# A change to a kernel

A Trainium2 kernel in raw Bass. Each change is traced through the code before it is run; then its result is given, and at the end why.

## The inputs

The reference program's inputs, by name, type and shape:

~~~text
x: float32 [6250, 96]
src: int32 [100000]
dst: int32 [100000]
edge_attr_96: float32 [100000, 96]
L0_gnn_W_edge: float32 [96, 96]
L0_gnn_b_edge: float32 [96]
L0_gnn_eps: float32 []
L0_gnn_W1: float32 [96, 96]
L0_gnn_b1: float32 [96]
L0_gnn_W2: float32 [96, 96]
L0_gnn_b2: float32 [96]
L1_gnn_W_sd: float32 [96, 96]
L1_gnn_b_sd: float32 [96]
L1_gnn_W_ds: float32 [96, 96]
L1_gnn_b_ds: float32 [96]
~~~

## The kernel

This version passes the check below. Parts that the changes do not touch are left out, as marked.

~~~python
from contextlib import ExitStack
import concourse.bass as bass
from concourse import mybir
F32, F16, I32 = mybir.dt.float32, mybir.dt.float16, mybir.dt.int32
ALU, ACT, AX = mybir.AluOpType, mybir.ActivationFunctionType, mybir.AxisListType
N, E, D = 6250, 100000, 96
P = 128
B = 125
NB = N // B
HT = 8
CH = -(-E // (2 * HT * P))
# ... lines 12 to 18 stand in the diff
GC = -(-NG // P)
GW = G * NB
PAIRS = 25
STRIPS = NG // (2 * PAIRS)
SW = 2 * B
STEP = 8
NEAR = (TT * P - P) // STEP + 1
SCALE = 1024.0
EPS = 1e-5
def bank(ps, name, dt=F32):
    return ps(name, [P, 512 if dt == F32 else 1024], dt)
def hold(eng, carrier, sem, value):
    eng.wait_ge(sem, value)
    eng.sem_inc(carrier, 1)
def norm_buffers(sb, tag):
    return [sb(f"{tag}_{n}", [B, NB, w], F32) for n, w in (("stats", 6), ("mv", 2), ("var", 1), ("inv", 1), ("off", 1), ("tmp", 1))]
def statistics(nc, dve, link, norm, X, k, b0, nb, s_sq):
    stats, mv, var = norm[:3]
    for b in range(b0, b0 + nb):
        last = nc.vector.bn_stats(stats[:, b, :], X[:, b, :])
    link(last)
    for b in range(b0, b0 + nb):
        last = nc.vector.bn_aggr(mv[:, b, :], stats[:, b, :])
    link(last)
    nc.vector.tensor_scalar(var[:, b0:b0 + nb, 0], mv[:, b0:b0 + nb, 1], EPS, None, ALU.add).then_inc(s_sq, 1)
def inverse_root(nc, dve, link, norm, k, b0, nb, s_sr, s_nm):
    _, mv, var, inv, off, tmp = norm
    v, i, o, t = (a[:, b0:b0 + nb, 0] for a in (var, inv, off, tmp))
    dve.wait_ge(s_sr, k + 1)
    link(nc.vector.reciprocal(i, i))
    link(nc.vector.tensor_tensor(t, i, i, ALU.mult))
    link(nc.vector.tensor_tensor(t, t, v, ALU.mult))
    link(nc.vector.tensor_scalar(t, t, -0.5, 1.5, ALU.mult, ALU.add))
    link(nc.vector.tensor_tensor(i, i, t, ALU.mult))
    nc.vector.scalar_tensor_tensor(out=o, in0=mv[:, b0:b0 + nb, 0], scalar=-1.0, in1=i, op0=ALU.mult, op1=ALU.mult).then_inc(s_nm, 1)
def root(nc, act, norm, k, b0, nb, s_sq, s_sr):
    act.wait_ge(s_sq, k + 1)
    nc.scalar.activation(norm[3][:, b0:b0 + nb, 0], norm[2][:, b0:b0 + nb, 0], ACT.Sqrt).then_inc(s_sr, 1)
def apply_norm(nc, act, norm, X, k, b0, nb, s_nm, s_ap):
    act.wait_ge(s_nm, k + 1)
    for b in range(b0, b0 + nb):
        last = nc.scalar.activation(X[:, b, :], X[:, b, :], ACT.Identity, bias=norm[4][:, b, :], scale=norm[3][:, b, :])
    last.then_inc(s_ap, 1)
def gnn(nc, x, xT, dst_t, near, dst_et, src_et, src_gather, eaT, weT, w1T, b1, w2T, eps, wsdT, wdsT, bsd, bds, out):
    nc.disable_value_cache = True
    whole = ExitStack()
    def sb_in(scope):
        return lambda name, shape, dt: scope.enter_context(nc.sbuf_tensor(name, shape, dt))
    def ps_in(scope):
        return lambda name, shape, dt: scope.enter_context(nc.psum_tensor(name, shape, dt))
    def sem(name):
        return whole.enter_context(nc.semaphore(name))
    with whole:
        sb = sb_in(whole)
        carrier = {e: sem(f"carrier_{e}") for e in ("pool", "dve")}
        acc = sb("acc", [P, max(ACCW, NB * 2 * D)], F32)
        X = sb("X", [B, NB, D], F32)
        rounds = sb("rounds", [1, 2], I32)
        nidx = sb("nidx", [P, GC], I32)
        thr = sb("thr", [P, 2, GC], F32)
        mask = sb("mask", [P, GC], F32)
        tile_f = sb("tile_f", [P, 2, GC], F32)
        tile_i = sb("tile_i", [P, 2, GC], I32)
        ruler = sb("ruler", [P, 2, P], F32)
        ones = sb("ones", [P, P], F32)
        rnf = sb("rnf", [1, 2], F32)
        rni = sb("rni", [1, 2], I32)
        iota16 = sb("iota16", [P, B], F16)
        keytab = sb("keytab", [P, GW], F16)
        ident = sb("ident", [P, P], F32)
        ident16 = sb("ident16", [P, P], F16)
        odeg = sb("odeg", [B, NB], F32)
        ideg = sb("ideg", [B, NB], F32)
        scl = sb("scl", [B, 2, NB], F32)
        coef = sb("coef", [B, 2, NB], F32)
        bias = [sb(f"bias{k}", [B, D], F32) for k in range(2)]
        layer0 = ExitStack()
        sb = sb_in(layer0)
        dloc = sb("dloc", [P, TILES], F32)
# ... lines 98 to 104 stand in the diff
        cols = sb("cols", [P, 2 * TC], F32)
        row = sb("row", [P, 2 * TC, P], F32)
        up_i = sb("up_i", [P, TT], I32)
        up = sb("up", [P, TT], F32)
        down = sb("down", [P, TT], F32)
        reach = [sb(f"reach{k}", [P, TT], F32) for k in range(2)]
        thr_i = sb("thr_i", [P, GC], I32)
        ends = sb("ends", [P, 2, GC], F32)
        we = sb("we", [D + 1, D], F32)
        ea = [sb(f"ea{h}", [D + 1, HT * P], F32) for h in range(2)]
        idx = [sb(f"idx{h}", [P, HT], I32) for h in range(2)]
        msg = [sb(f"msg{k}", [P, 4, D + 1], F32) for k in range(4)]
        s_we, s_one = sem("s_we"), sem("s_one")
        X_BLOCKS = 10
        s_x2 = [sem(f"s_x2{b}") for b in range(0, NB, X_BLOCKS)]
        ea_in = [sem(f"ea_in{h}") for h in range(2)]
        idx_in = [sem(f"idx_in{h}") for h in range(2)]
        xg_in = [sem(f"xg_in{k}") for k in range(4)]
        def load_sources(sp, h, i):
            sp.dma_start(idx[h][:, :], src_gather[bass.ds(i * 2 + h, 1), :, :].rearrange("a p t -> (a p) t")).then_inc(idx_in[h], 16)
        def load_attributes(sp, h, i):
            sp.dma_start(ea[h][0:D, :], eaT[:, bass.ds(i * (2 * HT * P) + h * HT * P, HT * P)]).then_inc(ea_in[h], 16)
        def gather_sources(k):
            h, q = divmod(k, 2)
            for j in range(4):
                nc.gpsimd.indirect_dma_start(out=msg[k][:, j, 0:D], out_offset=None, in_=x[:, :],
                                             in_offset=bass.IndirectOffsetOnAxis(ap=idx[h][:, 4 * q + j:4 * q + j + 1], axis=0)
                                             ).then_inc(xg_in[k], 16)
        tmin = row[:, 0:TC, :].rearrange("p c t -> p (c t)")
        tmax = row[:, TC:2 * TC, :].rearrange("p c t -> p (c t)")
        def high(dve, link, s, q):
            link(nc.vector.tensor_scalar(q, s, 8389.0, None, ALU.mult))
            link(nc.vector.tensor_scalar(q, q, 20, None, ALU.arith_shift_right))
        def rows(dve, link, k0, k1, s_wide, s_row, pr):
            for k in range(k0, k1):
                if k - k0 >= 4:
                    dve.wait_ge(s_row, k - k0 - 3)
                nc.vector.tensor_scalar(wide[:, k % 4, :], ones[:, :], cols[:, k:k + 1], None, ALU.mult).then_inc(s_wide, 1)
            for n, k in enumerate(range(k0, k1, 4)):
                m = min(4, k1 - k)
                dve.wait_ge(s_row, k - k0 + m)
                link(nc.vector.tensor_copy(row[:, k:k + m, :], pr[n][:, 0:m, :]))
        def row_products(pe, k0, k1, s_wide, s_row, pr):
            for k in range(k0, k1):
                pe.wait_ge(s_wide, k - k0 + 1)
                nc.tensor.matmul(pr[(k - k0) // 4][:, (k - k0) % 4, :], wide[:, k % 4, :], ident[:, :],
                                 start=True, stop=True).then_inc(s_row, 1)
        with ExitStack() as scope:
            sb, ps = sb_in(scope), ps_in(scope)
            dei = sb("dei", [P, TILES], I32)
            sei = sb("sei", [P, TILES], I32)
            key_i = sb("key_i", [P, GW], I32)
            zero = sb("zero", [P, 1], F32)
            s_zero = sem("s_zero")
            epsc = sb("epsc", [D, 1], F32)
            eps1 = sb("eps1", [D, 1], F32)
            pr = [ps(f"pr{i}", [P, 4, P], F32) for i in range(4)]
            s_di, s_dei, s_sei, s_x, s_eps, s_b = sem("s_di"), sem("s_dei"), sem("s_sei"), sem("s_x"), sem("s_eps"), sem("s_b")
            s_const, s_id, s_wide, s_row, s_v, s_e1, s_acc = (sem("s_const"), sem("s_id"), sem("s_wide"), sem("s_row"),
                                                              sem("s_v"), sem("s_e1"), sem("s_acc"))
            block = scope.enter_context(nc.Block())
            @block.sync
            def _(sp):
                for h in range(2):
                    load_sources(sp, h, 0)
                sp.dma_start(di[:, :].rearrange("p (c e) -> p c e", c=TC), dst_t.rearrange("(c p) e -> p c e", p=P)).then_inc(s_di, 16)
                sp.dma_start(sei[:, :], src_et).then_inc(s_sei, 16)
                sp.dma_start(dei[:, :], dst_et).then_inc(s_dei, 16)
                sp.dma_start(we[:, :], weT).then_inc(s_we, 16)
                sp.dma_start(epsc[:, :], eps.broadcast_to([D, 1])).then_inc(s_eps, 16)
                sp.dma_start(acc[0:D, 0:N], xT).then_inc(s_x, 16)
                sp.dma_start(bias[0][:, :], bsd.broadcast_to([B, D])).then_inc(s_b, 16)
                sp.dma_start(bias[1][:, :], bds.broadcast_to([B, D])).then_inc(s_b, 16)
                for h in range(2):
                    load_attributes(sp, h, 0)
                sp.wait_ge(s_b, 32)
            @block.gpsimd
            def _(pool):
                nc.gpsimd.memset(ident[:, :], 0.0).then_inc(s_id, 1)
                nc.gpsimd.memset(ident16[:, :], 0.0).then_inc(s_id, 1)
                nc.gpsimd.memset(ones[:, :], 1.0).then_inc(s_const, 1)
                pool.wait_ge(s_id, 2)
                for m in (ident, ident16):
                    nc.gpsimd.affine_select(out=m[:, :], in_=m[:, :], compare_op=ALU.not_equal, fill=1.0, base=0,
                                            pattern=[[-1, P]], channel_multiplier=1).then_inc(s_id, 1)
                nc.gpsimd.iota(up_i[:, :], pattern=[[1, TT]], base=0, channel_multiplier=0).then_inc(s_const, 1)
                nc.gpsimd.iota(thr_i[:, :], pattern=[[G * P, GC]], base=0, channel_multiplier=G).then_inc(s_const, 1)
                nc.gpsimd.iota(key_i[:, :], pattern=[[1, NB], [NB, G]], base=1, channel_multiplier=0).then_inc(s_const, 1)
                for k in range(4):
                    if k % 2 == 0:
                        pool.wait_ge(idx_in[k // 2], 16)
                    gather_sources(k)
            @block.tensor
            def _(pe):
                pe.wait_ge(s_id, 4)
                row_products(pe, 0, 2 * TC, s_wide, s_row, pr)
            @block.scalar
            def _(act):
                act.wait_ge(s_zero, 1)
                nc.scalar.activation(acc[D:D + 1, 0:ACCW], zero[D:D + 1, :].broadcast_to([1, ACCW]), ACT.Copy)
                act.wait_ge(s_eps, 16)
                nc.scalar.activation(eps1[:, :], epsc[:, :], ACT.Copy, bias=1.0).then_inc(s_e1, 1)
                act.wait_ge(s_e1, 1)
                act.wait_ge(s_x, 16)
                nc.scalar.activation(acc[0:D, 0:N], acc[0:D, 0:N], ACT.Copy, scale=eps1[:, :]).then_inc(s_acc, 1)
            @block.vector
            def _(dve):
                made = [0]
                def link(ins):
                    made[0] += 1
                    ins.then_inc(s_v, 1)
                    dve.wait_ge(s_v, made[0])
                nc.vector.memset(acc[0:D, N:ACCW], 0.0)
                nc.vector.memset(zero[:, :], 0.0).then_inc(s_zero, 1)
                for h in range(2):
                    nc.vector.memset(ea[h][D:D + 1, :], 1.0).then_inc(s_one, 1)
                for k in range(4):
                    nc.vector.memset(msg[k][:, :, D:D + 1], 1.0)
                dve.wait_ge(s_di, 16)
                for k, op in enumerate((ALU.min, ALU.max)):
                    link(nc.vector.tensor_reduce(cols[:, k * TC:(k + 1) * TC], di[:, :].rearrange("p (c e) -> p c e", c=TC), AX.X, op))
                dve.wait_ge(s_const, 1)
                rows(dve, link, 0, 2 * TC, s_wide, s_row, pr)
                dve.wait_ge(s_sei, 16)
                q = qi[:, :]
                high(dve, link, sei[:, :], q)
# ... lines 231 to 238 stand in the diff
                nc.vector.tensor_copy(keytab[:, :], key_i[:, :])
                nc.vector.tensor_copy(thr[:, 0, :], thr_i[:, :])
                nc.vector.tensor_scalar(thr[:, 1, :], thr_i[:, :], float(G - 1), None, ALU.add)
# ... lines 242 to 251 stand in the diff
            sb, ps = sb_in(scope), ps_in(scope)
            win = [sb(f"win{q}", [P, 4, W], F32) for q in range(2)]
# ... lines 254 to 260 stand in the diff
            sum_done = [sem(f"sum_done{q}") for q in range(2)]
            relu_done = [sem(f"relu_done{q}") for q in range(2)]
            hot_done = [sem(f"hot_done{q}") for q in range(2)]
            seg_done = [sem(f"seg_done{q}") for q in range(2)]
            added, s_rnd = sem("added"), sem("s_rnd")
            block = scope.enter_context(nc.Block())
            def count(eng):
                return eng.value_load(rounds[0:1, 0:1], min_val=1, max_val=N)
            def quarter(n, h):
                return n * 2 + (h + 1 + CREDIT)
            @block.sync
            def _(sp):
                def step(r, i):
                    n = sp.snap(r * CH + i)
                    for h in range(2):
                        for q in range(2):
                            sp.wait_ge(xg_in[2 * h + q], n * 64)
                        load_sources(sp, h, i)
                        sp.wait_ge(prod_done[1], quarter(n - 1, h))
                        load_attributes(sp, h, i)
                rnds = count(sp)
                with sp.Fori(0, rnds) as r:
                    with sp.Fori(1, CH) as i:
                        step(r, i)
                    with sp.If(sp.snap(rnds - r - 1)):
                        step(sp.snap(r + 1), 0)
            @block.gpsimd
            def _(pool):
                def step(r, i):
                    n = pool.snap(r * CH + i)
                    for h in range(2):
                        hold(pool, carrier["pool"], idx_in[h], n * 16 + 16)
                        for q in range(2):
                            hold(pool, carrier["pool"], seg_done[q], quarter(n - 1, h))
                            gather_sources(2 * h + q)
                rnds = count(pool)
                with pool.Fori(0, rnds) as r:
                    with pool.Fori(1, CH) as i:
                        step(r, i)
                    with pool.If(pool.snap(rnds - r - 1)):
                        step(pool.snap(r + 1), 0)
            @block.tensor
            def _(pe):
                for s in prod_done + seg_done:
                    pe.sem_inc(s, CREDIT)
                pe.wait_ge(s_we, 16)
                pe.wait_ge(s_one, 2)
                with pe.Fori(0, count(pe)) as r:
                    with pe.Fori(0, CH) as i:
                        n = pe.snap(r * CH + i)
                        def products(k):
                            h, q = divmod(k, 2)
                            if q == 0:
                                pe.wait_ge(ea_in[h], n * 16 + 16)
                            for j in range(4):
                                t = 4 * q + j
                                last = nc.tensor.matmul(pm[q][:, j, :], ea[h][:, t * P:(t + 1) * P], we[:, :], start=True, stop=True)
                            last.then_inc(prod_done[q], 1)
                        def segments(k):
                            h, q = divmod(k, 2)
# ... lines 321 to 327 stand in the diff
                            last.then_inc(seg_done[q], 1)
                        products(0)
                        for k in range(1, 4):
                            products(k)
                            segments(k - 1)
                        segments(3)
            @block.scalar
            def _(act):
                for s in relu_done:
                    act.sem_inc(s, CREDIT)
                with act.Fori(0, count(act)) as r:
                    with act.Fori(0, CH) as i:
                        n = act.snap(r * CH + i)
                        for k in range(4):
                            act.wait_ge(sum_done[k % 2], quarter(n, k // 2))
                            nc.scalar.activation(msg[k][:, :, 0:D], msg[k][:, :, 0:D], ACT.Relu).then_inc(relu_done[k % 2], 1)
            @block.vector
# ... lines 345 to 354 stand in the diff
                        for table, ruler, hot, w in ((dloc, iotaw, win, W), (lo_et, iota16, lo1, B), (hi_et, iota16, hi1, NB)):
                            last = nc.vector.tensor_tensor(
                                hot[q][:, :, :], ruler[:, 0:w].unsqueeze(1).broadcast_to([P, 4, w]),
                                table[:, bass.ds(t0, 4)].unsqueeze(2).broadcast_to([P, 4, w]), ALU.is_equal)
                        last.then_inc(hot_done[q], 1)
                    def add_source(k):
                        dve.wait_ge(prod_done[k % 2], quarter(n, k // 2))
                        dve.wait_ge(xg_in[k], n * 64 + 64)
                        nc.vector.tensor_tensor(msg[k][:, :, 0:D], msg[k][:, :, 0:D], pm[k % 2][:, :, :], ALU.add).then_inc(sum_done[k % 2], 1)
# ... lines 364 to 376 stand in the diff
                        onehots(k)
                        add_source(k)
                        accumulate(k - 1)
                        if beside and k == 2:
                            beside()
                    accumulate(3)
                with dve.Fori(0, count(dve)) as r:
                    EV = 3 + 4 * GC
                    nc.vector.memset(odeg[:, :], 0.0).then_inc(s_rnd, 1)
                    hold(dve, carrier["dve"], s_rnd, r * EV + 1)
                    with dve.Fori(0, GC) as c:
                        v = r * EV + c * 4
                        def ends_part(part):
                            e, pick = divmod(part, 2)
                            tiles, op, ruler = ((tmax, ALU.is_ge, down), (tmin, ALU.is_le, up))[e]
                            if pick:
                                hold(dve, carrier["dve"], s_rnd, v + (2 * e + 2))
                                nc.vector.tensor_reduce(ends[:, e, bass.ds(c, 1)], reach[e][:, :], AX.X, ALU.max).then_inc(s_rnd, 1)
                            else:
                                nc.vector.scalar_tensor_tensor(out=reach[e][:, :], in0=tiles, scalar=thr[:, e, bass.ds(c, 1)], in1=ruler[:, :],
                                                               op0=op, op1=ALU.mult).then_inc(s_rnd, 1)
                        for part in range(4):
                            steps(r, dve.snap(c * 4 + part), lambda: ends_part(part))
                        hold(dve, carrier["dve"], s_rnd, v + 5)
                    done = [4 * GC + 1]
                    def link(ins):
                        done[0] += 1
                        ins.then_inc(s_rnd, 1)
                        dve.wait_ge(s_rnd, r * EV + done[0])
                    with dve.Fori(4 * GC, CH) as i:
                        steps(r, i)
                    link(nc.vector.tensor_scalar(dloc[:, :], dloc[:, :], float(W), None, ALU.subtract))
                    nc.vector.tensor_scalar(first[:, :], first[:, :], float(W), float(N), ALU.add, ALU.min).then_inc(s_rnd, 1)
                    done[0] += 1
                    hold(dve, carrier["dve"], s_rnd, r * EV + done[0])
                    assert done[0] == EV, (done, EV)
        with ExitStack() as scope:
            ps = ps_in(scope)
            pdeg = bank(ps, "pdeg")
            t_v, t_deg, t_sq, t_din = sem("t_v"), sem("t_deg"), sem("t_sq"), sem("t_din")
            deg_rows = layer0.enter_context(nc.sbuf_tensor("deg_rows", [NB, B], F32))
            dg = layer0.enter_context(nc.sbuf_tensor("dg", [B, 2, NB], F32))
            dmax = layer0.enter_context(nc.sbuf_tensor("dmax", [B, 2, NB], F32))
            droot = layer0.enter_context(nc.sbuf_tensor("droot", [B, 2, NB], F32))
            dtmp = layer0.enter_context(nc.sbuf_tensor("dtmp", [B, 2, NB], F32))
            block = scope.enter_context(nc.Block())
            @block.sync
            def _(sp):
                sp.dma_start(deg_rows[:, :], acc[D:D + 1, 0:N].rearrange("o (b p) -> o b p", p=B)).then_inc(t_din, 16)
            @block.tensor
            def _(pe):
                pe.wait_ge(t_din, 16)
                nc.tensor.transpose(pdeg[0:B, 0:NB], deg_rows[:, :], ident[0:NB, 0:NB]).then_inc(t_deg, 1)
            @block.scalar
            def _(act):
                act.wait_ge(t_sq, 1)
                nc.scalar.activation(droot[:, :, :], dmax[:, :, :], ACT.Sqrt).then_inc(t_sq, 1)
            @block.vector
            def _(dve):
                made = [0]
                def link(ins):
                    made[0] += 1
                    ins.then_inc(t_v, 1)
                    dve.wait_ge(t_v, made[0])
                link(nc.vector.tensor_scalar(tile_f[:, 0, :], ends[:, 0, :], -1.0, float(TT), ALU.mult, ALU.add))
                link(nc.vector.tensor_scalar(tile_f[:, 0, :], tile_f[:, 0, :], float(TT - 1), None, ALU.min))
                link(nc.vector.tensor_scalar(tile_f[:, 1, :], ends[:, 1, :], -1.0, 0.0, ALU.add, ALU.max))
                for e in range(2):
                    nc.vector.tensor_copy(tile_i[:, e, :], tile_f[:, e, :])
                dve.wait_ge(t_deg, 1)
                link(nc.vector.tensor_copy(ideg[:, :], pdeg[0:B, 0:NB]))
                for k, deg in enumerate((odeg, ideg)):
                    link(nc.vector.tensor_scalar(dg[:, k, :], deg[:, :], 1.0, None, ALU.min))
                    link(nc.vector.tensor_scalar(dmax[:, k, :], deg[:, :], 1.0, None, ALU.max))
                dve.sem_inc(t_sq, 1)
                dve.wait_ge(t_sq, 2)
                link(nc.vector.reciprocal(droot[:, :, :], droot[:, :, :]))
                link(nc.vector.tensor_tensor(dtmp[:, :, :], droot[:, :, :], droot[:, :, :], ALU.mult))
                link(nc.vector.tensor_tensor(dtmp[:, :, :], dtmp[:, :, :], dmax[:, :, :], ALU.mult))
                link(nc.vector.tensor_scalar(dtmp[:, :, :], dtmp[:, :, :], -0.5, 1.5, ALU.mult, ALU.add))
# ... lines 457 to 460 left out
                link(nc.vector.tensor_tensor(bias[0][:, :], bias[0][:, :], bias[1][:, :], ALU.add))
                link(nc.vector.tensor_scalar(bias[0][:, :], bias[0][:, :], 0.5, None, ALU.mult))
        layer0.close()
        edges = whole.enter_context(nc.sbuf_tensor("edges", [P, GC, 2, P], I32))
        near_in = sem("near_in")
        def gather_near(pool):
            for c in range(GC):
                nc.gpsimd.indirect_dma_start(out=edges[:, c, :, :].rearrange("p d e -> p (d e)"), out_offset=None, in_=near[:, :],
                                             in_offset=bass.IndirectOffsetOnAxis(ap=nidx[:, c:c + 1], axis=0)).then_inc(near_in, 16)
        yz = [whole.enter_context(nc.sbuf_tensor(f"yz{k}", [B, NB, 2 * D], F16)) for k in range(2)]
        chunks = [(c, min(4, NB - c)) for c in range(0, NB, 4)]
        with ExitStack() as scope:
            sb, ps = sb_in(scope), ps_in(scope)
# ... lines 474 to 482 left out
            tile_dst = sb("tile_dst", [P, 2, GC, P], I32)
            hits = sb("hits", [P, GC, P], F32)
            edge = sb("edge", [P, 2, GC], F32)
            reach = sb("reach", [P, 1], F32)
            reach_w = sb("reach_w", [P, P], F32)
            ph_bank = bank(ps, "ph")
            ph = ph_bank[0:D, 0:CW]
            po = [bank(ps, f"po{k}")[0:B, :].rearrange("p (j f) -> p j f", j=4) for k in range(2)]
            pxt = bank(ps, "pxt")[0:D, 0:CW]
            pp = [ps(f"pp{k}", [P, 2, 512], F32)[0:B, :, 0:4 * D].rearrange("p a (j d f) -> p a j d f", j=2, d=2) for k in range(2)]
# ... lines 493 to 501 left out
            def _(sp):
# ... lines 503 to 508 left out
                for b in range(0, NB, X_BLOCKS):
                    sp.dma_start(X[:, b:b + X_BLOCKS, :], xb[:, b:b + X_BLOCKS, :]).then_inc(s_x2[b // X_BLOCKS], 16)
                sp.wait_ge(s_w, 80)
            @block.gpsimd
            def _(pool):
                for e in range(2):
                    for c in range(GC):
                        nc.gpsimd.indirect_dma_start(out=tile_dst[:, e, c, :], out_offset=None, in_=dst_t[:, :],
                                                     in_offset=bass.IndirectOffsetOnAxis(ap=tile_i[:, e, c:c + 1], axis=0)).then_inc(t_in[e], 16)
                for k, (b0, nb) in enumerate(chunks):
# ... lines 519 to 522 left out
                    xb = X[:, b0:b0 + nb, :]
                    nc.gpsimd.tensor_tensor(xb, xb, bias[0][:, :].unsqueeze(1).broadcast_to([B, nb, D]), ALU.add)
                    for d in range(2):
                        pool.wait_ge(s_hi, 2 * k + d + 1)
                        nc.gpsimd.tensor_tensor(yz[d][:, b0:b0 + nb, D:2 * D], ts[k % 4][:, d, 0:nb, :], yz[d][:, b0:b0 + nb, 0:D],
                                                ALU.subtract).then_inc(s_lo, 1)
            @block.tensor
            def _(pe):
                pe.wait_ge(s_w, 80)
                pe.wait_ge(s_on, 2)
                def up_product(k):
# ... lines 534 to 536 left out
                    nc.tensor.matmul(ph[:, 0:nb * B], w1[:, :], acc[0:D, b0 * B:(b0 + nb) * B], start=True, stop=True).then_inc(s_h, 1)
# ... lines 538 to 544 left out
                def turn(k):
# ... lines 546 to 549 left out
                    for j in range(nb):
                        last = nc.tensor.transpose(pxt[:, j * B:(j + 1) * B], X[:, b0 + j, :], ident[0:B, 0:B])
# ... lines 552 to 576 left out
            def _(act):
# ... lines 578 to 597 left out
                for k, (b0, nb) in enumerate(chunks):
# ... lines 599 to 605 left out
                    apply_norm(nc, act, norm, X, k, b0, nb, s_nm, s_ap)
# ... lines 607 to 612 left out
            def _(dve):
                made = [0]
                def link(ins):
                    made[0] += 1
                    ins.then_inc(s_v3, 1)
                    dve.wait_ge(s_v3, made[0])
                def scaled(k):
# ... lines 620 to 623 left out
                    for d in range(2):
                        nc.vector.tensor_tensor(ts[k % 4][:, d, 0:nb, :].rearrange("p (a j) f -> p a j f", j=2), pp[k % 2][:, 0:nb // 2, :, d, :],
                                                scl[:, d, b0:b0 + nb].rearrange("p (a j) -> p a j", j=2).unsqueeze(3).broadcast_to([B, nb // 2, 2, D]),
                                                ALU.mult).then_inc(s_ts, 1)
                def search(part):
                    if part < 2:
                        e, op = part, (ALU.is_ge, ALU.is_le)[part]
                        dve.wait_ge(t_in[e], 16 * GC)
                        link(nc.vector.tensor_tensor(hits[:, :, :], tile_dst[:, e, :, :], thr[:, e, :].unsqueeze(2).broadcast_to([P, GC, P]), op))
                        link(nc.vector.tensor_tensor(hits[:, :, :], hits[:, :, :], ruler[:, e, :].unsqueeze(1).broadcast_to([P, GC, P]), ALU.mult))
                        link(nc.vector.tensor_reduce(edge[:, e, :], hits[:, :, :], AX.X, ALU.max))
                        return
                    link(nc.vector.tensor_scalar(tile_f[:, :, :], tile_f[:, :, :], float(P), None, ALU.mult))
                    link(nc.vector.scalar_tensor_tensor(out=edge[:, 0, :], in0=tile_f[:, 0, :], scalar=float(P), in1=edge[:, 0, :],
                                                        op0=ALU.add, op1=ALU.subtract))
                    link(nc.vector.tensor_tensor(edge[:, 1, :], tile_f[:, 1, :], edge[:, 1, :], ALU.add))
# ... lines 640 to 643 left out
                    link(nc.vector.scalar_tensor_tensor(out=edge[:, 1, :], in0=nidx[:, :], scalar=-float(STEP), in1=edge[:, 1, :],
                                                        op0=ALU.mult, op1=ALU.add))
                    link(nc.vector.tensor_tensor(edge[:, 1, :], edge[:, 1, :], mask[:, :], ALU.mult))
                    link(nc.vector.tensor_reduce(reach[:, :], edge[:, 1, :], AX.X, ALU.max))
                    nc.vector.tensor_scalar(reach_w[:, :], ones[:, :], reach[:, :], None, ALU.mult).then_inc(t_reach, 1)
                for k in range(2):
                    nc.vector.memset(h1[k][D:D + 1, :], 1.0).then_inc(s_on, 1)
                for k, (b0, nb) in enumerate(chunks):
                    dve.wait_ge(s_o, k + 1)
                    dve.wait_ge(s_x2[(b0 + nb - 1) // X_BLOCKS], 16)
                    xb = X[:, b0:b0 + nb, :]
                    nc.vector.tensor_tensor(xb, xb, po[k % 2][:, 0:nb, 0:D], ALU.add).then_inc(s_oa, 1)
                    dve.wait_ge(s_oa, k + 1)
                    statistics(nc, dve, link, norm, X, k, b0, nb, s_sq)
# ... lines 658 to 663 left out
                link(nc.vector.tensor_reduce(rnf[:, 1:2], ph_bank[0:1, 0:P], AX.X, ALU.max))
                link(nc.vector.tensor_scalar(rni[:, 1:2], rnf[:, 1:2], float(P - 1), float(P), ALU.add, ALU.max))
# ... lines 666 to 669 left out
        agg = acc[0:B, 0:NB * 2 * D].rearrange("p (b f) -> p b f", b=NB)
# ... lines 671 to 673 left out
        with ExitStack() as scope:
            sb, ps = sb_in(scope), ps_in(scope)
            T = [sb(f"T{k}", [B, NB, SW], F16) for k in range(2)]
            qn = sb("qn", [P, GC, P], I32)
# ... lines 678 to 687 left out
            pt_bank = [bank(ps, f"pt{k}") for k in range(2)]
            pt = [b[0:B, 0:2 * GW].rearrange("p (g n) -> p g n", g=2) for b in pt_bank]
            px = [bank(ps, f"px{k}", F16)[0:B, 0:4 * P].rearrange("p (b h s) -> p b h s", b=2, h=2) for k in range(2)]
            pg = [bank(ps, f"pg{k}") for k in range(2)]
            pl_both = ps("pl", [P, 2, 512], F32)
# ... lines 693 to 709 left out
            added = sem("c_added")
# ... lines 711 to 735 left out
            def _(pool):
# ... lines 737 to 739 left out
                with pool.Fori(0, count(pool)) as r:
                    def step(b, u, k):
# ... lines 742 to 744 left out
                        hold(pool, carrier["pool"], staged, r * (2 * STRIPS) + (b * 2 + 2))
                        for p in range(PAIRS):
                            hold(pool, carrier["pool"], built, done(b_at + (p - RING)))
                            nc.gpsimd.tensor_scalar(LO[p % RING][:, 1, :], iota16[:, :], los[k][:, 2 * p + 1:2 * p + 2],
                                                    None, ALU.is_equal).then_inc(pool_hot, 1)
                            if p == PAIRS // 2:
                                lag = 1 if isinstance(b, int) and b == 0 else 2
                                hold(pool, carrier["pool"], summed, done(r * RP + (b * PAIRS - lag * PAIRS + PAIRS - 1)))
                                nc.gpsimd.tensor_copy(yst[k][:, :, :], y[:, bass.ds(b * 2, 2), :]).then_inc(y_in, 1)
                    strips(pool, step)
                    hold(pool, carrier["pool"], keyed, r + 1)
                    gather_near(pool)
                    hold(pool, carrier["pool"], near_in, r * (16 * GC) + 32 * GC)
            @block.tensor
            def _(pe):
                for s in (built, turned, summed, at_done):
                    pe.sem_inc(s, START)
                with pe.Fori(0, count(pe)) as r:
                    pe.wait_ge(keyed, r + 1)
                    pe.wait_ge(added, done(r * RP - 1))
# ... lines 765 to 771 left out
                    def step(b, u, k):
# ... lines 773 to 778 left out
                        def sum_slot(p):
# ... lines 780 to 782 left out
                            pe.wait_ge(added, done(u_at + (p - before(p))))
# ... lines 784 to 848 left out
            def _(dve):
                for s in (hot, added, at_kept):
                    dve.sem_inc(s, START)
                STEPS = 6
                with dve.Fori(0, count(dve)) as r:
                    v = [0]
                    def link(ins):
                        v[0] += 1
                        ins.then_inc(g_v, 1)
                        dve.wait_ge(g_v, r * STEPS + v[0])
                    dst_e, src_e = edges[:, :, 0, :], edges[:, :, 1, :]
                    dve.wait_ge(near_in, r * (16 * GC) + 16 * GC)
                    nc.vector.tensor_tensor(keyf[:, :, :], dst_e, thr[:, 0, :].unsqueeze(2).broadcast_to([P, GC, P]), ALU.subtract)
                    high(dve, link, src_e, qn[:, :, :])
                    nc.vector.scalar_tensor_tensor(out=lof[:, :, :], in0=qn[:, :, :], scalar=-float(B), in1=src_e, op0=ALU.mult, op1=ALU.add)
                    link(nc.vector.scalar_tensor_tensor(out=keyf[:, :, :], in0=keyf[:, :, :], scalar=float(NB), in1=qn[:, :, :],
                                                        op0=ALU.mult, op1=ALU.add))
                    link(nc.vector.tensor_scalar(keyf[:, :, :], keyf[:, :, :], 1.0, 0.0, ALU.add, ALU.max))
                    link(nc.vector.tensor_scalar(keyf[:, :, :], keyf[:, :, :], float(GW + 1), None, ALU.min))
                    link(nc.vector.tensor_scalar(nidx[:, :], nidx[:, :], float(P // STEP), float(NEAR - 1), ALU.add, ALU.min))
                    dve.sem_inc(keyed, 1)
                    dve.wait_ge(g_zero, 1)
                    hold(dve, carrier["dve"], tabled, r * len(turns) + len(turns))
                    def stage(b, k):
                        for table, strip in ((keyt, keys), (lot, los)):
                            nc.vector.tensor_copy(strip[k][:, :], table[:, bass.ds(b * (2 * PAIRS), 2 * PAIRS)]).then_inc(staged, 1)
                        hold(dve, carrier["dve"], staged, r * (2 * STRIPS) + (b * 2 + 2))
# ... lines 876 to 882 left out
                    def step(b, u, k):
# ... lines 884 to 892 left out
                        def add_slot(p):
                            dve.wait_ge(summed, done(u_at + p))
                            dve.wait_ge(added, done(u_at + (p - PAIRS)))
                            a = agg[:, 2 * p:2 * p + 2, :]
                            nc.vector.tensor_tensor(a, a, pg[p % 2][0:B, 0:4 * D].rearrange("p (h f) -> p h f", h=2), ALU.add).then_inc(added, 1)
# ... lines 898 to 906 left out
                        if u is not None:
# ... lines 908 to 911 left out
                            for part in range(2):
                                for blk in range(2):
                                    a = X[:, bass.ds(u * 2 + blk, 1), :].rearrange("p b f -> p (b f)")
                                    last = nc.vector.scalar_tensor_tensor(out=a, in0=cz[:, blk, part * D:(part + 1) * D], scalar=coef[:, 1, bass.ds(u * 2 + blk, 1)],
                                                                          in1=a, op0=ALU.mult, op1=ALU.add)
                                if part == 0:
                                    last.then_inc(at_half, 1)
                                    hold(dve, carrier["dve"], at_half, r * STRIPS + (u + 1))
# ... lines 920 to 922 left out
        with ExitStack() as scope:
            sb, ps = sb_in(scope), ps_in(scope)
# ... lines 925 to 930 left out
            def _(sp):
                ob = out.rearrange("(b p) f -> p b f", p=B)
                for k, (b0, nb) in enumerate(wide_chunks):
                    sp.wait_ge(f_ap, k + 1)
                    sp.dma_start(ob[:, b0:b0 + nb, :], X[:, b0:b0 + nb, :]).then_inc(f_out, 16)
                sp.wait_ge(f_out, 16 * len(wide_chunks))
            @block.gpsimd
            def _(pool):
                for b0, nb in wide_chunks:
                    a = agg[:, b0:b0 + nb, 0:D]
                    nc.gpsimd.tensor_tensor(a, a, agg[:, b0:b0 + nb, D:2 * D], ALU.add).then_inc(f_h, 1)
            @block.scalar
            def _(act):
                for k, (b0, nb) in enumerate(wide_chunks):
                    root(nc, act, norm, k, b0, nb, f_sq, f_sr)
                    apply_norm(nc, act, norm, X, k, b0, nb, f_nm, f_ap)
            @block.vector
            def _(dve):
                made = [0]
                def link(ins):
                    made[0] += 1
                    ins.then_inc(f_v, 1)
                    dve.wait_ge(f_v, made[0])
                for k, (b0, nb) in enumerate(wide_chunks):
                    dve.wait_ge(f_h, k + 1)
                    for b in range(b0, b0 + nb):
                        last = nc.vector.scalar_tensor_tensor(out=X[:, b, :], in0=agg[:, b, 0:D], scalar=coef[:, 0, b:b + 1],
                                                              in1=X[:, b, :], op0=ALU.mult, op1=ALU.add)
                    last.then_inc(f_a, 1)
                    dve.wait_ge(f_a, k + 1)
                    statistics(nc, dve, link, norm, X, k, b0, nb, f_sq)
# ... lines 962 to 965 left out
def kernel(x, src, dst, edge_attr_96, L0_gnn_W_edge, L0_gnn_b_edge, L0_gnn_eps, L0_gnn_W1, L0_gnn_b1, L0_gnn_W2, L0_gnn_b2,
# ... lines 967 to 976 left out
    def by_edge(a):
        return np.ascontiguousarray(padded(a, N, TILES * P).reshape(TILES, P).T)
# ... lines 979 to 981 left out
    ea = np.zeros((D, TILES * P), np.float32)
    ea[:, :E] = np.asarray(edge_attr_96).T
    arrays = {
# ... lines 985 to 989 left out
        "src_gather": np.ascontiguousarray(padded(src, 0, TILES * P).reshape(2 * CH, HT, P).transpose(0, 2, 1)),
# ... lines 991 to 1007 left out
~~~

## The check

Each version is built for the chip and then run in the instruction-level simulator with its race detector on. The run must end, and the outputs must be finite and agree with the reference within bounds. A version can fail by a data race, a semaphore race, a deadlock, NaN or inf, wrong values, a read of memory that it has not written, or a refusal by the build. The simulator fills memory that was never written with NaN and refuses most reads of bytes that still belong to an earlier tile.

## Change 1, to the kernel above

~~~diff
--- before.py
+++ after.py
@@ -12,7 +12,7 @@
 TILES = 2 * HT * CH
 TC = -(-TILES // P)
 TT = TC * P
-W = 32
+W = 64
 ACCW = N + W + 6
 G = 5
 NG = N // G
@@ -98,7 +98,9 @@
         hi_et = sb("hi_et", [P, TILES], F16)
         lo_et = sb("lo_et", [P, TILES], F16)
         iotaw = sb("iotaw", [P, W], F32)
-        first = sb("first", [1, TILES], I32)
+        first = sb("first", [1, TILES // 4], I32)
+        qmin = sb("qmin", [P, TILES // 4], F32)
+        qmax = sb("qmax", [1, TILES // 4], F32)
         di = sb("di", [P, TT], I32)
         qi = sb("qi", [P, TILES], I32)
         wide = sb("wide", [P, 4, P], F32)
@@ -231,8 +233,11 @@
                 nc.vector.tensor_copy(hi_et[:, :], q)
                 nc.vector.scalar_tensor_tensor(out=lo_et[:, :], in0=q, scalar=-float(B), in1=sei[:, :], op0=ALU.mult, op1=ALU.add)
                 dve.wait_ge(s_dei, 16)
-                nc.vector.tensor_tensor(dloc[:, :], dei[:, :], tmin[:, 0:TILES], ALU.subtract)
-                nc.vector.tensor_copy(first[:, :], tmin[0:1, 0:TILES])
+                link(nc.vector.tensor_reduce(qmin[:, :], tmin[:, 0:TILES].rearrange("p (q j) -> p q j", j=4), AX.X, ALU.min))
+                link(nc.vector.tensor_reduce(qmax[:, :], tmax[0:1, 0:TILES].rearrange("p (q j) -> p q j", j=4), AX.X, ALU.max))
+                nc.vector.tensor_tensor(dloc[:, :].rearrange("p (q j) -> p q j", j=4), dei[:, :].rearrange("p (q j) -> p q j", j=4),
+                                        qmin[:, :].unsqueeze(2).broadcast_to([P, TILES // 4, 4]), ALU.subtract)
+                nc.vector.tensor_copy(first[:, :], qmin[0:1, :])
                 dve.wait_ge(s_const, 4)
                 nc.vector.tensor_copy(iota16[:, :], up_i[:, 0:B])
                 nc.vector.tensor_copy(iotaw[:, :], up_i[:, 0:W])
@@ -242,10 +247,10 @@
                 nc.vector.tensor_scalar(mask[:, :], thr_i[:, :], float(N), None, ALU.is_lt)
                 nc.vector.tensor_scalar(down[:, :], up_i[:, :], -1.0, float(TT), ALU.mult, ALU.add)
                 nc.vector.tensor_scalar(up[:, :], up_i[:, :], 1.0, None, ALU.add)
-                link(nc.vector.tensor_tensor(reach[0][0:1, :], tmax[0:1, :], tmin[0:1, :], ALU.subtract))
+                link(nc.vector.tensor_tensor(qmax[:, :], qmax[:, :], qmin[0:1, :], ALU.subtract))
                 nc.vector.tensor_copy(ruler[:, 0, :], down[:, TT - P:TT])
                 nc.vector.tensor_copy(ruler[:, 1, :], up[:, 0:P])
-                link(nc.vector.tensor_reduce(rnf[:, 0:1], reach[0][0:1, :], AX.X, ALU.max))
+                link(nc.vector.tensor_reduce(rnf[:, 0:1], qmax[:, :], AX.X, ALU.max))
                 link(nc.vector.tensor_scalar(rni[:, 0:1], rnf[:, 0:1], float(W), None, ALU.add))
                 link(nc.vector.tensor_scalar(rounds[:, 0:1], rni[:, 0:1], W.bit_length() - 1, None, ALU.arith_shift_right))
         with ExitStack() as scope:
@@ -254,7 +259,7 @@
             lo1 = [sb(f"lo1{q}", [P, 4, B], F16) for q in range(2)]
             hi1 = [sb(f"hi1{q}", [P, 4, NB], F16) for q in range(2)]
             pm = [bank(ps, f"pm{q}")[:, 0:4 * D].rearrange("p (j f) -> p j f", j=4) for q in range(2)]
-            pw = [bank(ps, f"pw{q}")[0:D + 1, 0:4 * W].rearrange("p (j w) -> p j w", j=4) for q in range(2)]
+            pw = [bank(ps, f"pw{q}")[0:D + 1, 0:W] for q in range(2)]
             pd = [bank(ps, f"pd{h}")[0:B, 0:NB] for h in range(2)]
             CREDIT = 2
             prod_done = [sem(f"prod_done{q}") for q in range(2)]
@@ -321,7 +326,7 @@
                             pe.wait_ge(relu_done[q], quarter(n, h))
                             pe.wait_ge(hot_done[q], quarter(n, h))
                             for j in range(4):
-                                nc.tensor.matmul(pw[q][:, j, :], msg[k][:, j, :], win[q][:, j, :], start=True, stop=True)
+                                nc.tensor.matmul(pw[q], msg[k][:, j, :], win[q][:, j, :], start=(j == 0), stop=(j == 3))
                             for j in range(4):
                                 last = nc.tensor.matmul(pd[h][:, :], lo1[q][:, j, :], hi1[q][:, j, :],
                                                         start=(q == 0 and j == 0), stop=(q == 1 and j == 3))
@@ -345,10 +350,10 @@
             def _(dve):
                 for s in sum_done + hot_done:
                     dve.sem_inc(s, CREDIT)
-                regs = [dve.alloc_register(f"first_node{k}") for k in range(2 * HT)]
+                regs = [dve.alloc_register(f"first_node{k}") for k in range(4)]
                 def steps(r, i, beside=None):
                     n = dve.snap(r * CH + i)
-                    dve.load(regs, first[0:1, bass.ds(i * (2 * HT), 2 * HT)])
+                    dve.load(regs, first[0:1, bass.ds(i * 4, 4)])
                     node = [dve.snap(g, min_val=0, max_val=N) for g in regs]
                     def onehots(k):
                         t0, q = i * (2 * HT) + 4 * k, k % 2
@@ -364,13 +369,12 @@
                     def accumulate(k):
                         h, q = divmod(k, 2)
                         dve.wait_ge(seg_done[q], quarter(n, h))
-                        for j in range(4):
-                            a = acc[0:D + 1, bass.ds(node[4 * k + j], W)]
-                            nc.vector.tensor_tensor(a, a, pw[q][:, j, :], ALU.add).then_inc(added, 1)
-                            hold(dve, carrier["dve"], added, n * 18 + (4 * k + j + 1 + h))
+                        a = acc[0:D + 1, bass.ds(node[k], W)]
+                        nc.vector.tensor_tensor(a, a, pw[q], ALU.add).then_inc(added, 1)
+                        hold(dve, carrier["dve"], added, n * 6 + (k + 1 + h))
                         if q:
                             nc.vector.tensor_tensor(odeg[:, :], odeg[:, :], pd[h][:, :], ALU.add).then_inc(added, 1)
-                            hold(dve, carrier["dve"], added, n * 18 + 9 * (h + 1))
+                            hold(dve, carrier["dve"], added, n * 6 + 3 * (h + 1))
                     onehots(0)
                     add_source(0)
                     for k in range(1, 4):
~~~

### Trace

1. The diff, hunk by hunk.
 - `W` goes 32 to 64, which moves `ACCW`, `iotaw`, `win` and the pw width.
 - `first` shrinks to `[1, TILES // 4]` and `qmin` `[P, TILES // 4]` and `qmax` `[1, TILES // 4]` are new, all in layer0.
 - The preparation reduces tmin and tmax over groups of four tiles, makes `dloc` relative to `qmin`, and copies `first` from `qmin[0:1, :]`.
 - The round count comes from `qmax - qmin` instead of per-tile values in `reach[0]`.
 - `pw[q]` becomes a 2-D `[D+1, W]` view of its bank.
 - Four window matmuls become one accumulation group.
 - Registers drop from 16 to 4, and the load takes `bass.ds(i * 4, 4)`.
 - `accumulate` adds once per k, and the `added` counts use 6 per step in place of 18.

2. Sizes. CH = ceil(100000 / 2048) = 49, TILES = 16*49 = 784, TC = 7, TT = 896 and TILES // 4 = 196 exactly. ACCW = 6250 + 64 + 6 = 6320. `acc` has max(6320, 50*192 = 9600) columns, so it does not grow. In the loop scope `win` adds 2*512 bytes, `iotaw` adds 128, `qmin` and `qmax` add 784 each, and `first` gives back 2352. The net is +368 bytes per partition, which is small. Before the loop scope opens, the change is negative.

3. Who writes `qmin` and `qmax` before use? `tmin` and `tmax` are views of `row`, whose copies are each linked in `rows`. Each row product is `wide.T @ ident`, so every partition holds the same 128 tile values. Partition 0 is therefore valid for `qmax`, and all 128 are valid for `qmin`. The view of `tmin[:, 0:TILES]` as `p (q j)` is 784 = 196*4 contiguous columns. Reduction along X leaves [P,196], which matches the output, and the free axis is legal on VectorE.

4. Same-engine hazards on these. The Trainium skill's Vector engine page says that the DRAIN after every DVE op does not make a read after write on that engine safe. Both new reductions are inside `link`, which increments `s_v` and waits for `made[0]`. The subtraction into `dloc` and the copy into `first` come after both waits. `dei` is covered by `dve.wait_ge(s_dei, 16)`. The in-place `qmax` subtraction is linked before the reduction into `rnf`, and that one is linked before `rni`. Do the ruler copies still see `down` and `up`? Both are written before the linked `qmax` subtraction on the same queue, so its wait also stands between them and the ruler copies, as the old linked subtraction did.

5. Shapes and dtypes of the new subtraction. `dloc` and `dei` are viewed as [128,196,4], and `qmin` is broadcast to the same. An int32 input with an fp32 input gives fp32. Values reach 6250 at most, far below 2^24, so the arithmetic is exact. All operands start at partition 0, so no quadrant mismatch arises.

6. Does the quad base match what a step uses? In `onehots(k)`, `t0 = i*16 + 4*k` is tile 4*(4i+k), so it is quad 4i+k. Step i loads `first[4i .. 4i+3]` and `accumulate(k)` uses `node[k]`, the same quad. Step 0 loads entries 0..3, step 24 loads 96..99, and step 48 loads 192..195, the last of 196. On the product side, `msg[k]` with h, q covers tiles 8h+4q = 4k. The four tiles of a group all use that one base.

7. Are enough rounds run? An offset s needs floor(s/64)+1 rounds. The code forms (max + 64) >> 6 with `W.bit_length() - 1` = 6, which is that number. After each round `dloc` loses 64 and `first` gains 64, clamped to N. A clamp can only occur once the window start has passed N. From there, real destinations below N have negative `dloc` and match nothing. Padding destinations of N land on column N or beyond the real nodes.
 The last quad, tiles 780..783, holds real edges and padding. Its minimum comes from the real ones, and padding falls at offset 6250 minus that minimum, thus on column 6250. Only columns 0:N are read afterwards, as in `acc[D:D + 1, 0:N]`.

8. Bounds and initialisation. The highest window is 6250..6313. Rows 0..95 are zeroed in N:ACCW = 6250:6320 and row 96 over 0:ACCW. Both cover it, so the read-modify-write meets no unwritten column. `iotaw` copies `up_i[:, 0:64]` from 896 columns.

9. PSUM. Does the accumulation group clash with another? `pw[q]` sits alone in its bank; 64 fp32 are 256 bytes of 2 KiB. The Trainium skill's PSUM page says that `first_mm` clears the bits of the bank over the written quadrants, and that later matmuls add where the bit is set. Here j=0 starts and j=1..3 add on the same 97 partitions and 64 columns. The `pd[h]` group, open across q=0 and q=1, lies in another bank, so the start at q=1 for pw[1] does not clear it. Products go to the pm banks. The group sums four partial windows, which equals the four former adds when the base is shared.

10. May PE overwrite `pw[q]` while it is read? `segments(2)` waits `hot_done[0]` at quarter(n, 1) = 2n+4. That increment is on `onehots(2)`, issued after `accumulate(0)` in the k=1 trip. `accumulate(0)` ends in a hold on `added`, so the read of pw[0] has completed. For the next step, `onehots(0)` and then `onehots(1)` come after `accumulate(3)` and its odeg add with its hold. The removed per-j holds leave one hold per add, which still separates overlapping windows of adjacent quads.

11. `added` values. n=0: k=0 gives 1, k=1 gives 2, odeg 3, k=2 gives 2+1+1 = 4, k=3 gives 5, odeg 3*2 = 6. At n=1 the base is 6 and the first hold is 7. At n=48 it runs 289..294, and round 1 starts at n=49 with base 294. Waits and increments agree exactly, and only VectorE increments this semaphore in the printed lines; the later block uses `c_added`.

12. Reload of `first`. Its update at round end is followed by a hold at `r * EV + done[0]` before the next `dve.load`. EV is untouched, since `steps` never counted in `s_rnd`. `reach` is still written for all its columns by `ends_part` before each reduction. Operand `a` is [97,64] and `pw[q]` [97,64], with one PSUM input, which is legal.

13. Weighing. No fault was found. The riskiest new access is the read-modify-write of `acc[0:D + 1, bass.ds(node[k], W)]` from a group accumulated in `pw[q]`. It is closed by the wait on `seg_done[q]` and by `hold(dve, carrier["dve"], added, n * 6 + (k + 1 + h))`. The remaining doubt is a use of `W` or the old `first` in unprinted lines. The forecast is that the version passes.

Verdict before the run: it passes the check (chance of passing: 90 in 100).

### Result

The version passed the check.

## Why change 1 passed

A near version failed with a data race:

~~~text
RaceCondition: Single-core race (core 0)
READ(qmax) without proper synchronization with prior op WRITE(qmax) which is DVE instruction #34, but this READ is only synchronized with DVE instructions through #33.
Prior Instruction I-232 : DVE TensorReduce wait:S[s_v]>=9 out=[dt.float32@qmax_set:[[196, 1], [1, 196]]] in=[dt.float32@row_set+896:[[1792, 1], [4, 196], [1, 4]]] op=AluOpType.max axis=AxisListType.X 
Current Instruction I-244 : DVE TensorTensor out=[dt.float32@qmax_set:[[196, 1], [1, 196]]] in=[dt.float32@qmax_set:[[196, 1], [1, 196]], dt.float32@qmin_set:[[196, 1], [1, 196]]] op=AluOpType.subtract  update:S[s_v]++1
~~~

From that version to this one:

~~~diff
--- before.py
+++ after.py
@@ -235,5 +235,5 @@
                 dve.wait_ge(s_dei, 16)
                 link(nc.vector.tensor_reduce(qmin[:, :], tmin[:, 0:TILES].rearrange("p (q j) -> p q j", j=4), AX.X, ALU.min))
-                nc.vector.tensor_reduce(qmax[:, :], tmax[0:1, 0:TILES].rearrange("p (q j) -> p q j", j=4), AX.X, ALU.max)
+                link(nc.vector.tensor_reduce(qmax[:, :], tmax[0:1, 0:TILES].rearrange("p (q j) -> p q j", j=4), AX.X, ALU.max))
                 nc.vector.tensor_tensor(dloc[:, :].rearrange("p (q j) -> p q j", j=4), dei[:, :].rearrange("p (q j) -> p q j", j=4),
                                         qmin[:, :].unsqueeze(2).broadcast_to([P, TILES // 4, 4]), ALU.subtract)
~~~

The easiest place to break is the new `qmax` chain on VectorE. `link(nc.vector.tensor_reduce(qmax[:, :], ...))` writes it. Later `link(nc.vector.tensor_tensor(qmax[:, :], qmax[:, :], qmin[0:1, :], ALU.subtract))` reads it. No `link` stands between those two, and the one wait there, on `s_const`, says nothing of a VectorE write. So only the `link` on the reduction orders the pair.

The near version had a plain `tensor_reduce` there. Its message names this pair: I-232 writes `qmax`, and I-244 reads it synchronized only through DVE instruction #33, while the write is #34. The `s_v` wait for 9 on I-232 is the wait of the `qmin` link: 2 reductions into `cols`, 4 row copies, 2 links in `high`, then `qmin`. The restored link adds an increment and a wait for 10, before `dloc` and everything after it.

The deciding rule is the checker's, shown by the message: queue order on one engine does not order a write with a later read. The Vector engine page agrees that the DRAIN after every DVE op does not make such a read safe. It also reports that one intervening DVE op removed the measured stale read, and several stand between here, so the near version's effect on a chip is unclear and not run.

The trace in hindsight. The forecast was right. Step 4 decided it: it places both new reductions inside `link`, ahead of `dloc` and `first`, and follows `qmax` through its subtraction to `rnf` and `rni`. The near version's message confirms that the reduction's link is needed. Step 2's recount holds: 1024 + 128 + 784 + 784 - 2352 = 368 bytes per partition. Step 13 ranked another access as the riskiest, while the near version broke at the one step 4 had closed. Its open doubt about unprinted uses of the changed names is settled for the simulator by the pass; a chip run is not run.

To carry over. When a raw Bass change adds a buffer that VectorE writes and a later VectorE instruction reads, check that a semaphore wait on that write or on a later VectorE compute instruction, or an explicit drain, stands before the read; a wait for an earlier instruction, or one that says nothing of the write, like that on `s_const` here, does not cover it.
